# A change to a kernel

A Trainium2 kernel in raw Bass. Each change is traced through the code before it is run; then its result is given, and at the end why.

## The inputs

From the reference program:

~~~python
kernel_name = 'mk_conv_seq_d2_conv_nchw256_r2_9fb0ec'
_drawn_inputs = setup_inputs
def setup_inputs(seed: int=0):
    np.random.seed(seed)
    _w = jnp.asarray
    def _rec_inputs():
        import jax
        import jax.numpy as jnp
        _gk = jax.random.key(seed)
        x = 7.22e-05 + 1 * jax.random.normal(jax.random.fold_in(_gk, 1), (8, 128, 32, 32), jnp.float32)
        return x
    x = _rec_inputs()
    def _L0_conv_setup():
        import jax, jax.numpy as jnp
        import numpy as np
        C = 128
        C_BAR = C // 8
        key = jax.random.key(seed)
        ks = jax.random.split(key, 8)
        B, H, W = (8, 32, 32)
        s = lambda fan_in: 1.0 / np.sqrt(fan_in)
        x = jax.random.normal(ks[0], (B, C, H, W), dtype=jnp.float32)
        Wf = jax.random.normal(ks[1], (C_BAR, C), dtype=jnp.float32) * s(C)
        bf = jax.random.normal(ks[2], (C_BAR,), dtype=jnp.float32) * 0.01
        Wg = jax.random.normal(ks[3], (C_BAR, C), dtype=jnp.float32) * s(C)
        bg = jax.random.normal(ks[4], (C_BAR,), dtype=jnp.float32) * 0.01
        Wh = jax.random.normal(ks[5], (C, C), dtype=jnp.float32) * s(C)
        bh = jax.random.normal(ks[6], (C,), dtype=jnp.float32) * 0.01
        gamma = jnp.full((1,), 0.5, dtype=jnp.float32)
        return {'x': x, 'Wf': Wf, 'bf': bf, 'Wg': Wg, 'bg': bg, 'Wh': Wh, 'bh': bh, 'gamma': gamma}
    _L0_conv_all = _L0_conv_setup()
    _L0_conv_in = {k: v for k, v in _L0_conv_all.items() if k in ('Wf', 'bf', 'Wg', 'bg', 'Wh', 'bh', 'gamma')}
    del _L0_conv_all
    def _L1_conv_setup():
        import jax, jax.numpy as jnp
        import numpy as np
        NUM_GROUPS = 32
        NUM_FEATURES = 128
        EPS = 1e-05
        key = jax.random.key(seed)
        x = jax.random.normal(key, (32, NUM_FEATURES, 32, 32), dtype=jnp.float32)
        gamma = jnp.ones((NUM_FEATURES,), jnp.float32)
        beta = jnp.zeros((NUM_FEATURES,), jnp.float32)
        return {'x': x, 'gamma': gamma, 'beta': beta}
    _L1_conv_all = _L1_conv_setup()
    _L1_conv_in = {k: v for k, v in _L1_conv_all.items() if k in ('gamma', 'beta')}
    del _L1_conv_all
    return {'x': x, 'L0_conv_Wf': _L0_conv_in['Wf'], 'L0_conv_bf': _L0_conv_in['bf'], 'L0_conv_Wg': _L0_conv_in['Wg'], 'L0_conv_bg': _L0_conv_in['bg'], 'L0_conv_Wh': _L0_conv_in['Wh'], 'L0_conv_bh': _L0_conv_in['bh'], 'L0_conv_gamma': _L0_conv_in['gamma'], 'L1_conv_gamma': _L1_conv_in['gamma'], 'L1_conv_beta': _L1_conv_in['beta']}
def setup_inputs(seed=0):
    import zlib
    import numpy as np
    out = dict(_drawn_inputs(seed))
    spreads = {'L1_conv_gamma': (1.0, 0.2), 'L1_conv_beta': (0.0, 0.1)}
    factors = {'L0_conv_bf': 5.102, 'L0_conv_bg': 8.0, 'L0_conv_bh': 3.777}
    for name, (base, spread) in spreads.items():
        noise = np.random.default_rng([zlib.crc32(name.encode()), seed]).standard_normal(out[name].shape)
        drawn = base * np.exp(spread * noise) if base else spread * noise
        out[name] = jnp.asarray(drawn.astype(out[name].dtype))
    for name, factor in factors.items():
        out[name] = (out[name] * factor).astype(out[name].dtype)
    return out
~~~

## The kernel

This version passes the check below. Parts that the changes do not touch are left out, as marked.

~~~python
from contextlib import ExitStack
import numpy as np
import concourse.bass as bass
from concourse import mybir
F32 = mybir.dt.float32
F32R = mybir.dt.float32r
BF16 = mybir.dt.bfloat16
U32 = mybir.dt.uint32
ALU = mybir.AluOpType
ACT = mybir.ActivationFunctionType
# ... lines 11 to 32 stand in the diff
        def ps(name, shape):
# ... lines 34 to 54 stand in the diff
        squares = sb("squares", [P, N])
        yT = sb("yT", [P, T, 2 * P], F32R)
        gram_high = sb("gram_high", [P, P])
        gram_rows = sb("gram_rows", [P, P])
        sums = sb("sums", [P, H, B])
# ... lines 60 to 78 left out
        scl = sb("scl", [P, B])
        msc = sb("msc", [P, B])
        minv = sb("minv", [P, B])
        shf = sb("shf", [P, B])
        s_ps = [ps(f"s_ps{i}", [P, N]) for i in range(2)]
        o_ps = ps("o_ps", [P, N])
        w_ps = ps("w_ps", [P, N])
        head_in = [sem("head_in0"), sem("head_in1")]
        x_in = [None] + [sem(f"x_in{b}") for b in range(1, B)]
        table_in = sem("table_in")
        wfg_in = sem("wfg_in")
        const_in = sem("const_in")
# ... lines 91 to 102 stand in the diff
        max_ready = sem("max_ready")
        exp_done = sem("exp_done")
        rinv_ready = sem("rinv_ready")
        high_ready = sem("high_ready")
        low_ready = sem("low_ready")
        vh_ready = sem("vh_ready")
# ... lines 109 to 115 stand in the diff
        nsq_ready = sem("nsq_ready")
        rnorm_ready = sem("rnorm_ready")
        yT_made = sem("yT_made")
        yT_high = sem("yT_high")
        yT_ready = sem("yT_ready")
        gram_made = sem("gram_made")
        gram_half = sem("gram_half")
        gram_scaled = sem("gram_scaled")
        gram_turned = sem("gram_turned")
        gram_added = sem("gram_added")
# ... lines 126 to 136 left out
        v_out = sem("v_out")
        a_head = sem("a_head")
        a_out = sem("a_out")
# ... lines 140 to 199 stand in the diff
                                            ALU.max).then_inc(nsq_ready, 1)
                else:
                    pool.wait_ge(sq_ready, L + 2)
                    nc.gpsimd.tensor_scalar(nsq[:, L:B], last_sq[:, 0:1], last_sq[:, 1:2], NORM_FLOOR ** 2,
                                            ALU.add, ALU.max).then_inc(nsq_ready, 1)
# ... lines 205 to 210 stand in the diff
                nc.gpsimd.tensor_tensor(inv[:, g], var[:, g], mhalf[:, g], ALU.pow).then_inc(inv_ready, 1)
        @block.scalar
        def _(act):
            act.dma_start(wd[:, 0:WHT], wide[:, 0:WHT]).then_inc(wfg_in, 16)
# ... lines 215 to 282 stand in the diff
            for h in range(H):
                act.wait_ge(yT_made, L + 1 + h)
                nc.scalar.activation(yT[:, h * TH:(h + 1) * TH, 0:P],
                                     s_ps[h][:, halves[0]].rearrange("p (t c) -> p t c", c=P),
# ... lines 287 to 336 stand in the diff
            def scale_gram(b, product):
                dve.wait_ge(gram_made, b + 1)
                dve.wait_ge(rnorm_ready, b + 1)
                nc.vector.tensor_scalar(gram_high[:, :], product[:, 0:P], rnorm[:, b:b + 1], 0.5,
                                        ALU.mult, ALU.mult).then_inc(gram_half, 1)
                dve.wait_ge(gram_half, b + 1)
                nc.vector.scalar_tensor_tensor(gram_rows[:, :], product[:, P:2 * P], rnorm[:, b:b + 1],
                                               gram_high[:, :], ALU.mult, ALU.add).then_inc(gram_scaled, 1)
            def add_gram(b, turned):
                dve.wait_ge(gram_turned, b + 1)
# ... lines 347 to 411 stand in the diff
                                    ALU.add).then_inc(sums_ready, 1)
            dve.wait_ge(y_ready, H * B)
            nc.vector.tensor_tensor(stats[:, 0:B], sums[:, 0, :], sums[:, 1, :], ALU.add).then_inc(sums_ready, 1)
            add_gram(L, o_ps[:, BANK:BANK + P])
# ... lines 416 to 420 left out
            dve.wait_ge(gram_added, B + 1)
            step(nc.vector.tensor_scalar(half_mean[:, :], half_cos[:, :], 1.0 / B, None, ALU.mult))
            dve.wait_ge(half_turned, 1)
            step(nc.vector.scalar_tensor_tensor(cos[:, :], s_ps[0][:, BANK:BANK + P], 1.0 / B, half_mean[:, :],
                                                ALU.mult, ALU.add))
            step(nc.vector.scalar_tensor_tensor(nabs[:, :], cos[:, :], -1.0, cos[:, :], ALU.mult, ALU.min))
            step(nc.vector.max(top[:, :], nabs[:, :]))
            step(nc.vector.max_index(top_at[:, :], top[:, :], nabs[:, :]))
            iota = wd[:, IOTA:IOTA + P].rearrange("p (a c) -> p a c", a=1).to_broadcast([P, PARTNERS, P])
# ... lines 430 to 432 left out
            nc.vector.tensor_scalar(shares[:, :], stats[:, :], 1.0 / ((PARTNERS + 1) * N), None,
                                    ALU.mult).then_inc(sums_ready, 1)
            dve.wait_ge(member_T, 1)
            nc.vector.tensor_copy(memberT[:, :], w_ps[:, 0:P]).then_inc(memberT_ready, 1)
            dve.wait_ge(mom_made, 1)
            step(nc.vector.tensor_copy(mean[:, :], o_ps[:, 0:B]))
            step(nc.vector.tensor_tensor(msq[:, :], mean[:, :], mean[:, :], ALU.mult))
            nc.vector.scalar_tensor_tensor(var[:, :], o_ps[:, B:2 * B], GN_EPS, msq[:, :], ALU.add,
                                           ALU.subtract).then_inc(var_ready, 1)
            step(nc.vector.tensor_scalar(msc[:, :], mean[:, :], wd[:, GNG:GNG + 1], -1.0, ALU.mult, ALU.mult))
            for n, g in enumerate(GROUPS):
                dve.wait_ge(inv_ready, n + 1)
                nc.vector.tensor_scalar(scl[:, g], inv[:, g], wd[:, GNG:GNG + 1], None,
                                        ALU.mult).then_inc(scale_ready, 1)
                if n == 0:
                    nc.vector.tensor_scalar(shf[:, g], msc[:, g], inv[:, g], wd[:, GNB:GNB + 1], ALU.mult,
                                            ALU.add).then_inc(shift_ready, 1)
                else:
                    step(nc.vector.tensor_tensor(minv[:, g], inv[:, g], msc[:, g], ALU.mult))
                    nc.vector.tensor_scalar(shf[:, g], minv[:, g], wd[:, GNB:GNB + 1], None,
                                            ALU.add).then_inc(shift_ready, 1)
# ... lines 454 to 464 stand in the diff
            def keep_warm(to):
# ... lines 466 to 503 stand in the diff
                                               source[:, t * P:(t + 1) * P], ident)
                return last
            def gram(to, tiles):
                for t in tiles:
                    last = nc.tensor.matmul(to[:, 0:2 * P], yT[:, t, 0:P], yT[:, t, :], start=(t == 0),
                                            stop=(t == T - 1))
                return last
# ... lines 511 to 590 stand in the diff
            last.then_inc(gram_made, 1)
            turn_gram(L, o_ps[:, BANK:BANK + P])
            pe.wait_ge(gram_added, B + 1)
            nc.tensor.transpose(s_ps[0][:, BANK:BANK + P], half_cos[:, :], ident).then_inc(half_turned, 1)
            pe.wait_ge(ident_ready, 1)
            nc.tensor.matmul(w_ps[:, 0:P], ident_b[:, :], ident_b[:, :], start=True, stop=False)
            pe.wait_ge(partners_ready, 1)
            for k in range(PARTNERS):
                last = nc.tensor.matmul(w_ps[:, 0:P], partner[:, k, :], ident_b[:, :], start=False,
                                        stop=(k == PARTNERS - 1))
            last.then_inc(member_T, 1)
            pe.wait_ge(memberT_ready, 1)
            pe.wait_ge(sums_ready, 3)
            nc.tensor.matmul(o_ps[:, 0:2 * B], memberT[:, :], shares[:, :], start=True, stop=True).then_inc(mom_made, 1)
def kernel(x, L0_conv_Wf, L0_conv_bf, L0_conv_Wg, L0_conv_bg, L0_conv_Wh, L0_conv_bh, L0_conv_gamma,
# ... lines 606 to 609 left out
    a = {k: np.asarray(v) for k, v in locals().items() if k.startswith(("x", "L"))}
    B, C, Hh, Ww = a["x"].shape
    CB = a["L0_conv_Wf"].shape[0]
    wide = np.zeros((P, WIDE), f32)
    wide[:, WFG:WFG + P] = np.concatenate([a["L0_conv_Wf"].T] * 4 + [a["L0_conv_Wg"].T] * 4, axis=1)
# ... lines 615 to 618 left out
    wide[:, BFG] = np.concatenate([a["L0_conv_bf"]] * 4 + [a["L0_conv_bg"]] * 4)
    low = np.repeat(np.array([0, 1, 0, 1, 0, 0, 1, 1], f32), CB)
    wide[:, NMASK] = np.where(low > 0, f32(-1), f32(0))
    wide[:, GAMMA] = a["L0_conv_gamma"][0]
    wide[:, GNG] = a["L1_conv_gamma"]
    wide[:, GNB] = a["L1_conv_beta"]
    arrays = {"x_dram": np.ascontiguousarray(a["x"].reshape(B, C, Hh * Ww)), "wide_dram": wide}
    nc = bacc.Bacc("TRN2", target_bir_lowering=False, num_devices=1)
    args = [nc.dram_tensor(k, v.shape, F32, kind="ExternalInput").ap() for k, v in arrays.items()]
    args.append(nc.dram_tensor("out_dram", (B, C, Hh * Ww), F32, kind="ExternalOutput").ap())
    build(nc, *args)
    r = run_bass_kernel_spmd(nc, [arrays], core_ids=[0])
    return r.results[0]["out_dram"].reshape(B, C, Hh, Ww)
~~~

## The check

Each version is built for the chip and then run in the instruction-level simulator with its race detector on. The run must end, and the outputs must be finite and agree with the reference within bounds. A version can fail by a data race, a semaphore race, a deadlock, NaN or inf, wrong values, a read of memory that it has not written, or a refusal by the build. The simulator fills memory that was never written with NaN and refuses most reads of bytes that still belong to an earlier tile. The race detector takes semaphore waits and drains, with what follows from them, as order. Queue order serves between TensorE's matmuls and transposes, except in the row-tile case below; on another engine it does not order a compute instruction's write after an earlier compute instruction's read, whatever the distance. It also counts as data races, when nothing orders them, two engines on one PSUM bank and 32-partition quadrant, reads included; two matmuls from different row tiles of one tiling mode into one bank and quadrant; and two Pool instructions in which different Q7 cores both read or both write the same 16 partitions, the cores being counted from each operand's start partition. A wait on an engine's compute instruction covers its earlier compute instructions. Most reads of SBUF or PSUM bytes last written under another tensor's name are refused, padding included.

## Change 1, to the kernel above

~~~diff
--- before.py
+++ after.py
@@ -11,22 +11,39 @@
 AX_X = mybir.AxisListType.X
 P = 128
 BANK = 512
-AHEAD = 3
+AHEAD = 4
 SCALED = 2
-SPLIT = (3, 7)
+PROBS = 6
+PARTS = 5
 PARTNERS = 3
 NORM_FLOOR = 1e-12
 GN_EPS = 1e-5
 WARM_UPS = 8
 WFG, BFG, NMASK, GAMMA, GNG, GNB, WHT = 0, 128, 129, 130, 131, 132, 133
 BH, IDENT, IOTA, WIDE = WHT + 128, WHT + 256, WHT + 384, WHT + 512
+WHOLE_FIRST = (0, 1, 2, 4)
+WHOLE_LATER = (0, 4)
+SCORED_FIRST = (3, 4, 6, 7, 9, 10, 11, 12)
 def build(nc, x, wide, out):
     B, C, N = x.shape
     T = N // P
     H = N // BANK
     KP = 4 * 16
-    assert C == P and H == 2 and T == 8 and B % 2 == 0 and B >= 4
-    assert all(SCALED <= t < T for t in SPLIT)
+    TH = T // H
+    L = B - 1
+    TILES = T * B
+    assert C == P and H == 2 and T == 8 and B >= 3
+    def is_split(n):
+        return n % T not in (WHOLE_FIRST if n < T else WHOLE_LATER)
+    SPLIT_TILES = [n for n in range(TILES) if is_split(n)]
+    WHOLE_TILES = [n for n in range(TILES) if not is_split(n)]
+    split_at = {n: i for i, n in enumerate(SPLIT_TILES)}
+    whole_at = {n: i for i, n in enumerate(WHOLE_TILES)}
+    def scored_before(b, t):
+        return min(SCORED_FIRST[t] if b == 0 else T * b + t + AHEAD + 1, TILES)
+    def newly_scored(b, t):
+        before = SCORED_FIRST[0] if b == 0 and t == 0 else scored_before(*divmod(T * b + t - 1, T))
+        return range(before, scored_before(b, t))
     with ExitStack() as ctx:
         def sb(name, shape, dt=F32):
             return ctx.enter_context(nc.sbuf_tensor(name, shape, dt))
@@ -34,21 +51,20 @@
             return ctx.enter_context(nc.psum_tensor(name, shape, F32))
         def sem(name):
             return ctx.enter_context(nc.semaphore(name))
-        x_all = sb("x_all", [P, B, N])
-        y_all = sb("y_all", [P, B, N])
+        xy = sb("xy", [P, B, N])
         wd = sb("wd", [P, WIDE])
         warm = sb("warm", [P, BANK], BF16)
-        fg32 = sb("fg32", [P, N])
+        low_bias = sb("low_bias", [P, 1])
         fg_neg = sb("fg_neg", [P, N], F32R)
-        f_parts = [sb(f"f_parts{i}", [P, N], F32R) for i in range(2)]
-        g_parts = [sb(f"g_parts{i}", [P, N], F32R) for i in range(2)]
+        fg_parts = [sb(f"fg_parts{i}", [P, N], F32R) for i in range(2)]
+        g_rows = [sb(f"g_rows{i}", [P, N], F32R) for i in range(2)]
         values = [sb(f"values{i}", [P, T, P]) for i in range(2)]
-        probs = [sb(f"probs{i}", [P, N]) for i in range(T)]
+        probs = [sb(f"probs{i}", [P, N]) for i in range(PROBS)]
         vnorm = [sb(f"vnorm{i}", [P, P]) for i in range(T)]
-        probs_high = [sb(f"probs_high{i}", [P, N], F32R) for i in range(len(SPLIT))]
-        probs_low = [sb(f"probs_low{i}", [P, N], F32R) for i in range(len(SPLIT))]
-        v_high = [sb(f"v_high{i}", [P, P], F32R) for i in range(len(SPLIT))]
-        v_low = [sb(f"v_low{i}", [P, P], F32R) for i in range(len(SPLIT))]
+        probs_high = [sb(f"probs_high{i}", [P, N], F32R) for i in range(PARTS)]
+        probs_low = [sb(f"probs_low{i}", [P, N], F32R) for i in range(PARTS)]
+        v_high = [sb(f"v_high{i}", [P, P], F32R) for i in range(T)]
+        v_low = [sb(f"v_low{i}", [P, P], F32R) for i in range(T)]
         nmax = sb("nmax", [P, T])
         rsum = sb("rsum", [P, T])
         rinv = sb("rinv", [P, T])
@@ -91,12 +107,12 @@
         warm_set = sem("warm_set")
         halves_set = sem("halves_set")
         zeros_set = sem("zeros_set")
+        bias_ready = sem("bias_ready")
         fg_proj = sem("fg_proj")
-        fg_copied = sem("fg_copied")
         neg_ready = sem("neg_ready")
-        g_ready = sem("g_ready")
-        f_head = sem("f_head")
-        f_ready = sem("f_ready")
+        parts_ready = sem("parts_ready")
+        g_head = sem("g_head")
+        g_moved = [sem("g_moved0"), sem("g_moved1")]
         v_proj = sem("v_proj")
         v_ready = sem("v_ready")
         scores = sem("scores")
@@ -109,7 +125,7 @@
         vl_ready = sem("vl_ready")
         vn_ready = sem("vn_ready")
         first_half = sem("first_half")
-        probs_used = sem("probs_used")
+        attended = sem("attended")
         y_ready = sem("y_ready")
         sq_ready = sem("sq_ready")
         sums_ready = sem("sums_ready")
@@ -140,60 +156,48 @@
         stored = sem("stored")
         ident = wd[:, IDENT:IDENT + P]
         halves = [slice(h * BANK, (h + 1) * BANK) for h in range(H)]
-        TH = T // H
-        L = B - 1
+        f_rows, g_part_rows = slice(0, KP), slice(KP, P)
         ACT_IMAGES = [b for b in range(B) if b % 3 == 2]
         VEC_IMAGES = [b for b in range(1, B) if b % 3 != 2]
         GROUPS = [slice(0, 1), slice(1, 3), slice(3, B)]
         def shifts_for(b):
             return next(n for n, g in enumerate(GROUPS) if b < g.stop) + 1
-        WHOLE = [t for t in range(T) if t not in SPLIT]
-        def ahead(b, t, par):
-            return (b, t, par) if t < T else (b + 1, t - T, 1 - par)
-        def split_count(b, t):
-            return len(SPLIT) * b + SPLIT.index(t) + 1
-        def whole_count(b, t):
-            return len(WHOLE) * b + WHOLE.index(t) + 1
-        def run_stages(stage):
-            for b in range(B):
-                stage(b, b % 2, first=b == 0, previous=b > 0, turn=b > 1, project=b < L)
         block = ctx.enter_context(nc.Block())
         @block.sync
         def _(sp):
             for h in range(H):
-                sp.dma_start(x_all[:, 0, halves[h]], x[0][:, halves[h]]).then_inc(head_in[h], 16)
+                sp.dma_start(xy[:, 0, halves[h]], x[0][:, halves[h]]).then_inc(head_in[h], 16)
             for b in range(1, B):
                 if b == 2:
                     sp.wait_ge(const_in, 16)
-                sp.dma_start(x_all[:, b, :], x[b]).then_inc(x_in[b], 16)
+                sp.dma_start(xy[:, b, :], x[b]).then_inc(x_in[b], 16)
+            for b in range(1, B):
+                for h in range(H):
+                    sp.wait_ge(parts_ready, H * b + h + 1)
+                    sp.dma_start(g_rows[b % 2][f_rows, halves[h]].bitcast(F32),
+                                 fg_parts[b % 2][g_part_rows, halves[h]].bitcast(F32)).then_inc(g_moved[h], 16)
             sp.wait_ge(v_out, 1)
-            sp.dma_start(out[0][:, halves[0]], y_all[:, 0, halves[0]]).then_inc(stored, 16)
+            sp.dma_start(out[0][:, halves[0]], xy[:, 0, halves[0]]).then_inc(stored, 16)
             sp.wait_ge(a_head, 1)
-            sp.dma_start(out[0][:, halves[1]], y_all[:, 0, halves[1]]).then_inc(stored, 16)
+            sp.dma_start(out[0][:, halves[1]], xy[:, 0, halves[1]]).then_inc(stored, 16)
             for n, b in enumerate(VEC_IMAGES):
                 sp.wait_ge(v_out, n + 2)
-                sp.dma_start(out[b], y_all[:, b, :]).then_inc(stored, 16)
+                sp.dma_start(out[b], xy[:, b, :]).then_inc(stored, 16)
             sp.wait_ge(stored, 16 * (B + 1))
         @block.gpsimd
         def _(pool):
             nc.gpsimd.memset(mhalf[:, :], -0.5).then_inc(halves_set, 1)
             pool.wait_ge(halves_set, 1)
-            def parts_f(b):
-                for h in range(H):
-                    pool.wait_ge(neg_ready, H * b + h + 1)
-                    if b >= 2:
-                        pool.wait_ge(scores, T * (b - 1))
-                    nc.gpsimd.tensor_tensor(f_parts[b % 2][0:KP, halves[h]], fg32[0:KP, halves[h]],
-                                            fg_neg[0:KP, halves[h]].bitcast(F32), ALU.add).then_inc(f_ready, 1)
-            pool.wait_ge(neg_ready, H)
-            pool.wait_ge(zeros_set, 4)
-            nc.gpsimd.tensor_tensor(f_parts[0][0:KP, halves[1]], fg32[0:KP, halves[1]],
-                                    fg_neg[0:KP, halves[1]].bitcast(F32), ALU.add).then_inc(f_ready, 1)
-            for b in range(B):
-                if b == 0:
-                    parts_f(1)
-                if b + 2 < B:
-                    parts_f(b + 2)
+            for i in range(2):
+                nc.gpsimd.memset(g_rows[i][g_part_rows, :].bitcast(F32), 0.0).then_inc(zeros_set, 1)
+            pool.wait_ge(zeros_set, 2)
+            def low_part(n):
+                i = split_at[n]
+                pool.wait_ge(high_ready, i + 1)
+                nc.gpsimd.tensor_tensor(probs_low[i % PARTS][:, :], probs[n % PROBS][:, :],
+                                        probs_high[i % PARTS][:, :].bitcast(F32),
+                                        ALU.subtract).then_inc(low_ready, 1)
+            def invert_norm(b):
                 if b < L:
                     pool.wait_ge(sq_ready, b + 1)
                     nc.gpsimd.tensor_scalar(nsq[:, b:b + 1], stats[:, b + B:b + B + 1], NORM_FLOOR ** 2, None,
@@ -205,6 +209,12 @@
                 pool.wait_ge(nsq_ready, b + 1)
                 nc.gpsimd.tensor_tensor(rnorm[:, b:b + 1], nsq[:, b:b + 1], mhalf[:, 0:1],
                                         ALU.pow).then_inc(rnorm_ready, 1)
+            for n in SPLIT_TILES:
+                low_part(n)
+                b, t = divmod(n, T)
+                if b > 0 and t == 5:
+                    invert_norm(b - 1)
+            invert_norm(L)
             pool.wait_ge(table_in, 1)
             pool.wait_ge(var_ready, 1)
             for g in GROUPS:
@@ -215,68 +225,65 @@
             act.dma_start(wd[:, WHT:WIDE], wide[:, WHT:WIDE]).then_inc(const_in, 16)
             act.wait_ge(halves_set, 1)
             nc.scalar.activation(inv[:, 0:1], mhalf[:, 0:1], ACT.Exp).then_inc(table_in, 1)
-            def copy_fg(b, h):
+            def negate_high(b, h):
                 act.wait_ge(fg_proj, H * b + h + 1)
-                nc.scalar.activation(fg32[:, halves[h]], w_ps[:, halves[h]], ACT.Identity,
-                                     bias=wd[:, BFG:BFG + 1]).then_inc(fg_copied, 1)
-                act.wait_ge(fg_copied, H * b + h + 1)
-                nc.scalar.activation(fg_neg[:, halves[h]], fg32[:, halves[h]], ACT.Copy,
-                                     scale=wd[:, NMASK:NMASK + 1]).then_inc(neg_ready, 1)
-            def exp(b, t, par, fresh=False):
-                act.wait_ge(max_ready, T * b + t + 1)
-                if not fresh:
-                    act.wait_ge(probs_used, T * (b - 1) + t + 1)
-                nc.scalar.activation(probs[t][:, :], s_ps[t % 2][:, :], ACT.Exp, bias=nmax[:, t:t + 1],
-                                     accum_out=rsum[:, t:t + 1]).then_inc(exp_done, 1)
-            def high_part(b, t, par):
-                act.wait_ge(exp_done, T * b + t + 1)
-                nc.scalar.activation(probs_high[SPLIT.index(t)][:, :], probs[t][:, :],
+                if b > 0:
+                    act.wait_ge(parts_ready, H * (b - 1) + h + 1)
+                nc.scalar.activation(fg_neg[:, halves[h]], w_ps[:, halves[h]], ACT.Identity,
+                                     bias=low_bias[:, 0:1], scale=wd[:, NMASK:NMASK + 1]).then_inc(neg_ready, 1)
+            def exp(n):
+                act.wait_ge(max_ready, n + 1)
+                if n >= PROBS:
+                    act.wait_ge(attended, n - PROBS + 1)
+                nc.scalar.activation(probs[n % PROBS][:, :], s_ps[n % 2][:, :], ACT.Exp,
+                                     bias=nmax[:, n % T:n % T + 1],
+                                     accum_out=rsum[:, n % T:n % T + 1]).then_inc(exp_done, 1)
+            def high_part(n):
+                i = split_at[n]
+                act.wait_ge(exp_done, n + 1)
+                if i >= PARTS:
+                    act.wait_ge(attended, SPLIT_TILES[i - PARTS] + 1)
+                nc.scalar.activation(probs_high[i % PARTS][:, :], probs[n % PROBS][:, :],
                                      ACT.Copy).then_inc(high_ready, 1)
-            def scale_values(b, t, par, fresh=False):
-                act.wait_ge(rinv_ready, T * b + t + 1)
-                if t == WHOLE[0] or fresh:
-                    act.wait_ge(v_ready, H * b + 1)
-                if t == next(w for w in WHOLE if w >= TH):
-                    act.wait_ge(v_ready, H * b + 2)
-                if not fresh:
-                    act.wait_ge(probs_used, T * (b - 1) + t + 1)
-                nc.scalar.activation(vnorm[t][:, :], values[par][:, t, :], ACT.Copy,
+            def scale_values(n):
+                b, t = divmod(n, T)
+                act.wait_ge(rinv_ready, n + 1)
+                act.wait_ge(v_ready, H * b + t // TH + 1)
+                if b > 0:
+                    act.wait_ge(attended, n - T + 1)
+                nc.scalar.activation(vnorm[t][:, :], values[b % 2][:, t, :], ACT.Copy,
                                      scale=rinv[:, t:t + 1]).then_inc(vn_ready, 1)
-            def stage(b, par, first, previous, turn, project):
+            act.wait_ge(wfg_in, 16)
+            act.wait_ge(bias_ready, 1)
+            for h in range(H):
+                negate_high(0, h)
+            exp(0)
+            exp(1)
+            scale_values(0)
+            exp(2)
+            scale_values(1)
+            for b in range(B):
                 for t in range(T):
-                    if project or t + AHEAD < T:
-                        exp(*ahead(b, t + AHEAD, par), fresh=first and t + AHEAD < T)
-                    if (project or t + SCALED < T) and (t + SCALED) % T in WHOLE:
-                        scale_values(*ahead(b, t + SCALED, par), fresh=first and t + SCALED < T)
-                    if (project or t + AHEAD < T) and (t + AHEAD) % T in SPLIT:
-                        high_part(*ahead(b, t + AHEAD, par))
-                    if t == 0 and previous:
+                    if t < 2 and b < L:
+                        negate_high(b + 1, t)
+                    for n in newly_scored(b, t):
+                        exp(n)
+                        if is_split(n):
+                            high_part(n)
+                    n = T * b + t + SCALED
+                    if n < TILES and not is_split(n):
+                        scale_values(n)
+                    if t == 0 and b > 0:
                         act.wait_ge(y_ready, H * b)
-                        nc.scalar.activation(squares[:, :], y_all[:, b - 1, :], ACT.Square,
+                        nc.scalar.activation(squares[:, :], xy[:, b - 1, :], ACT.Square,
                                              accum_out=stats[:, b - 1 + B:b + B]).then_inc(sq_ready, 1)
-                    if t == 1 and project:
-                        act.wait_ge(g_ready, H * (b + 1))
-                        if first:
-                            act.wait_ge(f_head, 1)
-                        act.wait_ge(f_ready, H * b + 1)
-                        copy_fg(b + 1, 0)
-                    if t == 2 and project:
-                        copy_fg(b + 1, 1)
-                    if t == 3 and previous:
+                    if t == 2 and b > 0:
                         act.wait_ge(yT_made, b)
                         nc.scalar.activation(yT[:, :, 0:P], w_ps[:, :].rearrange("p (t c) -> p t c", c=P),
                                              ACT.Copy).then_inc(yT_high, 1)
-            act.wait_ge(wfg_in, 16)
-            for h in range(H):
-                copy_fg(0, h)
-            for t in range(AHEAD):
-                exp(0, t, 0, fresh=True)
-                if t > 0:
-                    scale_values(0, t - 1, 0, fresh=True)
-            run_stages(stage)
             def square(h):
                 act.wait_ge(y_ready, H * L + 1 + h)
-                nc.scalar.activation(squares[:, halves[h]], y_all[:, L, halves[h]], ACT.Square,
+                nc.scalar.activation(squares[:, halves[h]], xy[:, L, halves[h]], ACT.Square,
                                      accum_out=last_sq[:, h:h + 1]).then_inc(sq_ready, 1)
             square(0)
             act.wait_ge(gram_made, L)
@@ -287,50 +294,50 @@
                                      ACT.Copy).then_inc(yT_high, 1)
             square(1)
             act.wait_ge(shift_ready, 1)
-            nc.scalar.activation(y_all[:, 0, halves[1]], y_all[:, 0, halves[1]], ACT.Identity, bias=shf[:, 0:1],
+            nc.scalar.activation(xy[:, 0, halves[1]], xy[:, 0, halves[1]], ACT.Identity, bias=shf[:, 0:1],
                                  scale=scl[:, 0:1]).then_inc(a_head, 1)
             for n, b in enumerate(ACT_IMAGES):
                 act.wait_ge(shift_ready, shifts_for(b))
-                nc.scalar.activation(y_all[:, b, :], y_all[:, b, :], ACT.Identity, bias=shf[:, b:b + 1],
+                nc.scalar.activation(xy[:, b, :], xy[:, b, :], ACT.Identity, bias=shf[:, b:b + 1],
                                      scale=scl[:, b:b + 1]).then_inc(a_out, 1)
                 act.wait_ge(a_out, n + 1)
-                act.dma_start(out[b], y_all[:, b, :]).then_inc(stored, 16)
+                act.dma_start(out[b], xy[:, b, :]).then_inc(stored, 16)
         @block.vector
         def _(dve):
-            def row_max(b, t, par):
-                dve.wait_ge(scores, T * b + t + 1)
-                nc.vector.reduce_max(nmax[:, t:t + 1], s_ps[t % 2][:, :], AX_X, negate=True).then_inc(max_ready, 1)
-            def invert_sum(b, t, par):
-                dve.wait_ge(exp_done, b * T + t + 1)
-                nc.vector.reciprocal(rinv[:, t:t + 1], rsum[:, t:t + 1]).then_inc(rinv_ready, 1)
-            def split_parts(b, t, par):
-                n = SPLIT.index(t)
-                dve.wait_ge(rinv_ready, b * T + t + 1)
-                nc.vector.tensor_scalar(v_high[n][:, :], values[par][:, t, :], rinv[:, t:t + 1], None,
+            def row_max(n):
+                dve.wait_ge(scores, n + 1)
+                nc.vector.reduce_max(nmax[:, n % T:n % T + 1], s_ps[n % 2][:, :], AX_X,
+                                     negate=True).then_inc(max_ready, 1)
+            def invert_sum(n):
+                dve.wait_ge(exp_done, n + 1)
+                nc.vector.reciprocal(rinv[:, n % T:n % T + 1], rsum[:, n % T:n % T + 1]).then_inc(rinv_ready, 1)
+            def split_values(n):
+                b, t = divmod(n, T)
+                dve.wait_ge(rinv_ready, n + 1)
+                dve.wait_ge(v_ready, H * b + t // TH + 1)
+                nc.vector.tensor_scalar(v_high[t][:, :], values[b % 2][:, t, :], rinv[:, t:t + 1], None,
                                         ALU.mult).then_inc(vh_ready, 1)
-                dve.wait_ge(high_ready, split_count(b, t))
-                nc.vector.tensor_tensor(probs_low[n][:, :], probs[t][:, :], probs_high[n][:, :].bitcast(F32),
-                                        ALU.subtract).then_inc(low_ready, 1)
-                dve.wait_ge(vh_ready, split_count(b, t))
-                nc.vector.scalar_tensor_tensor(v_low[n][:, :], values[par][:, t, :], rinv[:, t:t + 1],
-                                               v_high[n][:, :].bitcast(F32), ALU.mult,
+                dve.wait_ge(vh_ready, split_at[n] + 1)
+                nc.vector.scalar_tensor_tensor(v_low[t][:, :], values[b % 2][:, t, :], rinv[:, t:t + 1],
+                                               v_high[t][:, :].bitcast(F32), ALU.mult,
                                                ALU.subtract).then_inc(vl_ready, 1)
-            def parts(to, rows, columns, done):
-                nc.vector.tensor_tensor(to[0:KP, columns], fg32[rows, columns], fg_neg[rows, columns].bitcast(F32),
-                                        ALU.add).then_inc(done, 1)
-            f_rows, g_rows = slice(0, KP), slice(KP, P)
-            def add_value_bias(b, par, h, source):
+            def parts(to, rows, h, done):
+                nc.vector.scalar_tensor_tensor(to, w_ps[rows, halves[h]], wd[rows, BFG:BFG + 1],
+                                               fg_neg[rows, halves[h]].bitcast(F32), ALU.add,
+                                               ALU.add).then_inc(done, 1)
+            def make_parts(b, h):
+                dve.wait_ge(neg_ready, H * b + h + 1)
+                parts(fg_parts[b % 2][:, halves[h]], slice(0, P), h, parts_ready)
+            def add_value_bias(b, h, source):
                 dve.wait_ge(v_proj, H * b + h + 1)
                 bias = wd[:, BH:BH + P].rearrange("p (a c) -> p a c", a=1).to_broadcast([P, TH, P])
-                nc.vector.tensor_tensor(values[par][:, h * TH:(h + 1) * TH, :],
+                nc.vector.tensor_tensor(values[b % 2][:, h * TH:(h + 1) * TH, :],
                                         source[:, halves[h]].rearrange("p (t c) -> p t c", c=P),
                                         bias, ALU.add).then_inc(v_ready, 1)
-            def residual(b):
-                dve.wait_ge(probs_used, T * (b + 1))
-                for h in range(H):
-                    nc.vector.scalar_tensor_tensor(y_all[:, b, halves[h]], o_ps[:, halves[h]], wd[:, GAMMA:GAMMA + 1],
-                                                   x_all[:, b, halves[h]], ALU.mult, ALU.add,
-                                                   accum_out=sums[:, h, b:b + 1]).then_inc(y_ready, 1)
+            def residual(b, h):
+                nc.vector.scalar_tensor_tensor(xy[:, b, halves[h]], o_ps[:, halves[h]], wd[:, GAMMA:GAMMA + 1],
+                                               xy[:, b, halves[h]], ALU.mult, ALU.add,
+                                               accum_out=sums[:, h, b:b + 1]).then_inc(y_ready, 1)
             def low_part(tiles, source):
                 nc.vector.tensor_tensor(yT[:, tiles, P:2 * P], source.rearrange("p (t c) -> p t c", c=P),
                                         yT[:, tiles, 0:P].bitcast(F32), ALU.subtract).then_inc(yT_ready, 1)
@@ -347,65 +354,61 @@
                 dve.wait_ge(gram_added, b + 1)
                 nc.vector.scalar_tensor_tensor(half_cos[:, :], turned, rnorm[:, b:b + 1], half_cos[:, :],
                                                ALU.mult, ALU.add).then_inc(gram_added, 1)
-            def stage(b, par, first, previous, turn, project):
-                for t in range(T):
-                    if t == 2 and turn:
-                        add_gram(b - 2, w_ps[:, BANK:BANK + P])
-                    if project or t + AHEAD < T:
-                        row_max(*ahead(b, t + AHEAD, par))
-                    if project or t + SCALED < T:
-                        invert_sum(*ahead(b, t + SCALED, par))
-                    if t in (4, 5) and previous:
-                        h = t - 4
-                        dve.wait_ge(yT_high, b)
-                        low_part(slice(h * TH, (h + 1) * TH), w_ps[:, halves[h]])
-                    if t == 6 and project:
-                        add_value_bias(b + 1, 1 - par, 0, w_ps)
-                    if t == T - 1 and project:
-                        residual(b)
-                    if (project or t + SCALED < T) and (t + SCALED) % T in SPLIT:
-                        split_parts(*ahead(b, t + SCALED, par))
-                    if t == 0 and turn:
-                        scale_gram(b - 2, w_ps)
-                    if t == 0 and previous:
-                        add_value_bias(b, par, 1, w_ps)
-                    if t in (2, 3) and project:
-                        dve.wait_ge(neg_ready, H * (b + 1) + t - 1)
-                        parts(g_parts[1 - par], g_rows, halves[t - 2], g_ready)
             nc.vector.memset(warm[:, :], 0.0).then_inc(warm_set, 1)
-            for i in range(2):
-                nc.vector.memset(f_parts[i][KP:P, :].bitcast(F32), 0.0).then_inc(zeros_set, 1)
-                nc.vector.memset(g_parts[i][KP:P, :].bitcast(F32), 0.0).then_inc(zeros_set, 1)
             nc.vector.memset(half_cos[:, :], 0.0).then_inc(gram_added, 1)
             dve.wait_ge(wfg_in, 16)
+            nc.vector.tensor_tensor(low_bias[:, :], wd[:, BFG:BFG + 1], wd[:, NMASK:NMASK + 1],
+                                    ALU.mult).then_inc(bias_ready, 1)
             for h in range(H):
                 dve.wait_ge(neg_ready, h + 1)
-                parts(g_parts[0], g_rows, halves[h], g_ready)
+                parts(g_rows[0][f_rows, halves[h]], g_part_rows, h, g_head)
                 if h == 0:
-                    parts(f_parts[0], f_rows, halves[0], f_head)
+                    make_parts(0, 0)
             dve.wait_ge(const_in, 16)
-            for h in range(H):
-                add_value_bias(0, 0, h, o_ps)
-            for t in range(2):
-                row_max(0, t, 0)
-            invert_sum(0, 0, 0)
-            row_max(0, 2, 0)
-            invert_sum(0, 1, 0)
+            add_value_bias(0, 0, o_ps)
+            row_max(0)
+            add_value_bias(0, 1, o_ps)
+            row_max(1)
+            invert_sum(0)
+            make_parts(0, 1)
+            row_max(2)
+            invert_sum(1)
             nc.vector.tensor_copy(ident_b[:, :], ident).then_inc(ident_ready, 1)
-            run_stages(stage)
+            for b in range(B):
+                for t in range(T):
+                    if t == 0 and b > 0:
+                        dve.wait_ge(attended, T * b)
+                        for h in range(H):
+                            residual(b - 1, h)
+                    if t in (1, 2) and b < L:
+                        make_parts(b + 1, t - 1)
+                    if t in (5, 6) and b < L:
+                        add_value_bias(b + 1, t - 5, w_ps)
+                    for n in newly_scored(b, t):
+                        row_max(n)
+                    n = T * b + t + SCALED
+                    if n < TILES:
+                        invert_sum(n)
+                        if is_split(n):
+                            split_values(n)
+                    if t == 0 and b > 1:
+                        add_gram(b - 2, w_ps[:, BANK:BANK + P])
+                    if t == 3 and b > 0:
+                        dve.wait_ge(yT_high, b)
+                        for h in range(H):
+                            low_part(slice(h * TH, (h + 1) * TH), w_ps[:, halves[h]])
+                    if t == 7 and b > 0:
+                        scale_gram(b - 1, w_ps)
             for h in range(H):
                 if h == 0:
                     dve.wait_ge(first_half, 1)
                 else:
-                    dve.wait_ge(probs_used, T * B)
-                nc.vector.scalar_tensor_tensor(y_all[:, L, halves[h]], o_ps[:, halves[h]], wd[:, GAMMA:GAMMA + 1],
-                                               x_all[:, L, halves[h]], ALU.mult, ALU.add,
-                                               accum_out=sums[:, h, L:L + 1]).then_inc(y_ready, 1)
-            scale_gram(L - 1, w_ps)
+                    dve.wait_ge(attended, TILES)
+                residual(L, h)
+            add_gram(L - 1, w_ps[:, BANK:BANK + P])
             for h in range(H):
                 dve.wait_ge(yT_high, L + 1 + h)
                 low_part(slice(h * TH, (h + 1) * TH), s_ps[h][:, halves[0]])
-            add_gram(L - 1, w_ps[:, BANK:BANK + P])
             scale_gram(L, o_ps)
             dve.wait_ge(sq_ready, L + 2)
             nc.vector.tensor_tensor(stats[:, 2 * B - 1:2 * B], last_sq[:, 0:1], last_sq[:, 1:2],
@@ -454,11 +457,11 @@
                 dve.wait_ge(scale_ready, n + 1)
                 dve.wait_ge(shift_ready, n + 1)
                 if n == 0:
-                    nc.vector.tensor_scalar(y_all[:, 0, halves[0]], y_all[:, 0, halves[0]], scl[:, 0:1], shf[:, 0:1],
+                    nc.vector.tensor_scalar(xy[:, 0, halves[0]], xy[:, 0, halves[0]], scl[:, 0:1], shf[:, 0:1],
                                             ALU.mult, ALU.add).then_inc(v_out, 1)
                 for b in VEC_IMAGES:
                     if shifts_for(b) == n + 1:
-                        nc.vector.tensor_scalar(y_all[:, b, :], y_all[:, b, :], scl[:, b:b + 1], shf[:, b:b + 1],
+                        nc.vector.tensor_scalar(xy[:, b, :], xy[:, b, :], scl[:, b:b + 1], shf[:, b:b + 1],
                                                 ALU.mult, ALU.add).then_inc(v_out, 1)
         @block.tensor
         def _(pe):
@@ -466,38 +469,47 @@
                 for _ in range(WARM_UPS):
                     nc.tensor.matmul(to[:, halves[0]], warm[:, 0:P], warm[:, :], start=True, stop=True)
             def project_fg(b, h):
-                return nc.tensor.matmul(w_ps[:, halves[h]], wd[:, WFG:WFG + P], x_all[:, b, halves[h]],
-                                        start=True, stop=True)
-            def project_values(source, to, h):
+                nc.tensor.matmul(w_ps[:, halves[h]], wd[:, WFG:WFG + P], xy[:, b, halves[h]],
+                                 start=True, stop=True).then_inc(fg_proj, 1)
+            def project_values(b, to, h):
                 for t in range(h * TH, (h + 1) * TH):
-                    last = nc.tensor.matmul(to[:, t * P:(t + 1) * P], source[:, t * P:(t + 1) * P],
+                    last = nc.tensor.matmul(to[:, t * P:(t + 1) * P], xy[:, b, t * P:(t + 1) * P],
                                             wd[:, WHT:WHT + P], start=True, stop=True)
                 last.then_inc(v_proj, 1)
-            def score(t, par):
+            def score(n):
+                b, t = divmod(n, T)
+                if n >= 2:
+                    pe.wait_ge(exp_done, n - 1)
+                if t == 0 and b > 0:
+                    pe.wait_ge(g_moved[0], 16 * b)
+                    pe.wait_ge(g_moved[1], 16 * b)
+                if t % TH == 0:
+                    pe.wait_ge(parts_ready, H * b + t // TH + 1)
                 for h in halves:
-                    last = nc.tensor.matmul(s_ps[t % 2][:, h], f_parts[par][:, t * P:(t + 1) * P],
-                                            g_parts[par][:, h], start=True, stop=True)
+                    last = nc.tensor.matmul(s_ps[n % 2][:, h], fg_parts[b % 2][:, t * P:(t + 1) * P],
+                                            g_rows[b % 2][:, h], start=True, stop=True)
                 last.then_inc(scores, 1)
-            def attend(b, t, after=None, halves_apart=False):
-                if t in SPLIT:
-                    pe.wait_ge(vl_ready, split_count(b, t))
+            def attend(n):
+                b, t = divmod(n, T)
+                if is_split(n):
+                    i = split_at[n]
+                    pe.wait_ge(vl_ready, i + 1)
+                    pe.wait_ge(low_ready, i + 1)
+                    high, low = probs_high[i % PARTS], probs_low[i % PARTS]
+                    products = [(v_high[t], high), (v_low[t], high), (v_high[t], low)]
                 else:
-                    pe.wait_ge(vn_ready, whole_count(b, t))
+                    pe.wait_ge(vn_ready, whole_at[n] + 1)
+                    products = [(vnorm[t], probs[n % PROBS])]
                 for h in range(H):
-                    if after is not None:
-                        pe.wait_ge(y_ready, H * (after - 1) + h + 1)
-                    if t in SPLIT:
-                        n = SPLIT.index(t)
-                        products = [(v_high[n], probs_high[n]), (v_low[n], probs_high[n]), (v_high[n], probs_low[n])]
-                    else:
-                        products = [(vnorm[t], probs[t])]
-                    for n, (weights, rows) in enumerate(products):
+                    if t == 0 and b > 0:
+                        pe.wait_ge(y_ready, H * (b - 1) + h + 1)
+                    for k, (weights, rows) in enumerate(products):
                         last = nc.tensor.matmul(o_ps[:, halves[h]], weights[:, :], rows[:, halves[h]],
-                                                start=(t == 0 and n == 0),
-                                                stop=(t == T - 1 and n == len(products) - 1))
-                    if h == 0 and halves_apart:
+                                                start=(t == 0 and k == 0),
+                                                stop=(t == T - 1 and k == len(products) - 1))
+                    if h == 0 and n == TILES - 1:
                         last.then_inc(first_half, 1)
-                last.then_inc(probs_used, 1)
+                last.then_inc(attended, 1)
             def transposes(source, to, tiles, first=0):
                 for t in tiles:
                     last = nc.tensor.transpose(to[:, (t - first) * P:(t - first + 1) * P],
@@ -511,80 +523,67 @@
             def turn_gram(b, to):
                 pe.wait_ge(gram_scaled, b + 1)
                 nc.tensor.transpose(to, gram_rows[:, :], ident).then_inc(gram_turned, 1)
-            def stage(b, par, first, previous, turn, project):
-                for t in range(T):
-                    if project or t + AHEAD < T:
-                        pe.wait_ge(exp_done, T * b + t + AHEAD - 1)
-                        if t + AHEAD == T:
-                            pe.wait_ge(g_ready, H * (b + 2))
-                            pe.wait_ge(f_ready, H * b + 2)
-                        if t + AHEAD == TH:
-                            pe.wait_ge(f_ready, H * b + 1)
-                        _, tile, its_par = ahead(b, t + AHEAD, par)
-                        score(tile, its_par)
-                    if t == 4 and previous:
-                        if project:
-                            pe.wait_ge(fg_copied, H * (b + 2))
-                        transposes(y_all[:, b - 1, :], w_ps, range(TH, T)).then_inc(yT_made, 1)
-                    if first and t == 0:
-                        pe.wait_ge(v_ready, H)
-                    attend(b, t, b if t == 0 and previous else None,
-                           halves_apart=not project and t == T - 1)
-                    if t == 1 and project and not first:
-                        if turn:
-                            pe.wait_ge(gram_scaled, b - 1)
-                        pe.wait_ge(x_in[b + 1], 16)
-                        project_fg(b + 1, 0).then_inc(fg_proj, 1)
-                    if t == 1 and previous:
-                        pe.wait_ge(v_ready, H * (b + 1))
-                    if t == 1 and turn:
-                        turn_gram(b - 2, w_ps[:, BANK:BANK + P])
-                    if t == 2 and project and not first:
-                        if turn:
-                            pe.wait_ge(gram_added, b)
-                        project_fg(b + 1, 1).then_inc(fg_proj, 1)
-                    if t == 3 and previous:
-                        if project:
-                            pe.wait_ge(fg_copied, H * (b + 1) + 1)
-                        else:
-                            pe.wait_ge(gram_added, b)
-                        transposes(y_all[:, b - 1, :], w_ps, range(TH))
-                    if t in (5, 6) and project:
-                        if previous:
-                            pe.wait_ge(yT_ready, H * (b - 1) + t - 4)
-                        else:
-                            pe.wait_ge(fg_copied, 2 * H)
-                        project_values(x_all[:, b + 1, :], w_ps, t - 5)
-                if previous:
-                    if project:
-                        pe.wait_ge(v_ready, H * (b + 1) + 1)
-                    pe.wait_ge(yT_ready, H * b)
-                    gram(w_ps, range(T)).then_inc(gram_made, 1)
+            def next_fg(b, h):
+                pe.wait_ge(x_in[b + 1], 16)
+                if b == 0:
+                    pe.wait_ge(parts_ready, h + 1)
+                    pe.wait_ge(g_head, h + 1)
+                elif b == 1:
+                    pe.wait_ge(v_ready, H * b + h + 1)
+                elif h == 0:
+                    pe.wait_ge(gram_scaled, b - 1)
+                else:
+                    pe.wait_ge(gram_added, b)
+                project_fg(b + 1, h)
+            def turn_y(b):
+                if b < L:
+                    pe.wait_ge(parts_ready, H * (b + 2))
+                else:
+                    pe.wait_ge(gram_added, b)
+                transposes(xy[:, b - 1, :], w_ps, range(T)).then_inc(yT_made, 1)
+            def next_values(b, h):
+                if b == 0:
+                    pe.wait_ge(parts_ready, H + h + 1)
+                else:
+                    pe.wait_ge(yT_ready, H * (b - 1) + h + 1)
+                project_values(b + 1, w_ps, h)
             pe.wait_ge(warm_set, 1)
             keep_warm(o_ps)
             pe.wait_ge(wfg_in, 16)
             for h in range(H):
                 pe.wait_ge(head_in[h], 16)
-                project_fg(0, h).then_inc(fg_proj, 1)
+                project_fg(0, h)
             pe.wait_ge(const_in, 16)
             for h in range(H):
-                project_values(x_all[:, 0, :], o_ps, h)
-            pe.wait_ge(zeros_set, 4)
-            pe.wait_ge(g_ready, H)
-            pe.wait_ge(f_head, 1)
-            score(0, 0)
-            score(1, 0)
-            pe.wait_ge(x_in[1], 16)
-            pe.wait_ge(fg_copied, H)
-            for h in range(H):
-                project_fg(1, h).then_inc(fg_proj, 1)
-            pe.wait_ge(exp_done, 1)
-            score(2, 0)
-            run_stages(stage)
+                project_values(0, o_ps, h)
+            pe.wait_ge(zeros_set, 2)
+            pe.wait_ge(g_head, H)
+            for n in range(SCORED_FIRST[0]):
+                score(n)
+            pe.wait_ge(v_ready, H)
+            for b in range(B):
+                for t in range(T):
+                    for n in newly_scored(b, t):
+                        score(n)
+                    if t < 2 and b < L:
+                        next_fg(b, t)
+                    attend(T * b + t)
+                    if t == 2 and b > 0:
+                        turn_y(b)
+                    if t in (4, 5) and b < L:
+                        next_values(b, t - 4)
+                    if t == 6 and b > 0:
+                        if b < L:
+                            pe.wait_ge(v_ready, H * (b + 1) + 1)
+                        pe.wait_ge(yT_ready, H * b)
+                        gram(w_ps, range(T)).then_inc(gram_made, 1)
+                    if t == 7 and b > 0:
+                        if b < L:
+                            pe.wait_ge(v_ready, H * (b + 2))
+                        turn_gram(b - 1, w_ps[:, BANK:BANK + P])
             for h in range(H):
                 pe.wait_ge(y_ready, H * L + 1 + h)
-                transposes(y_all[:, L, :], s_ps[h], range(h * TH, (h + 1) * TH), first=h * TH).then_inc(yT_made, 1)
-            turn_gram(L - 1, w_ps[:, BANK:BANK + P])
+                transposes(xy[:, L, :], s_ps[h], range(h * TH, (h + 1) * TH), first=h * TH).then_inc(yT_made, 1)
             for h in range(H):
                 pe.wait_ge(yT_ready, H * L + 1 + h)
                 last = gram(o_ps, range(h * TH, (h + 1) * TH))
~~~

### Trace

1. Hunks in order.
- Constants: `AHEAD=4`, `PROBS=6`, `PARTS=5`. `SPLIT_TILES` = 3,5,6,7,9,10,11,13,…; `newly_scored`.
- SBUF: `xy` replaces `x_all`/`y_all`; new `low_bias`, `fg_parts`, `g_rows`; 6 `probs`, 5+5 parts, 8+8 `v_high`/`v_low`.
- Semaphores: `bias_ready`, `parts_ready`, `g_head`, `g_moved[2]`, `attended`.
- SP: SBUF-to-SBUF moves into `g_rows`.
- Pool: zeroes `g_rows[64:128]`, runs `low_part`, re-places `invert_norm`.
- ACT: `negate_high` reads `w_ps`; ring indices.
- DVE: `parts` reads `w_ps`, `residual` in place, new step order.
- PE: new order on both banks of `w_ps`.

2. Space per partition in KiB: `xy` 32, `wd` 2.5, `warm` 1, `fg_neg` 4, `fg_parts` 8, `g_rows` 8, `values` 8, `probs` 24, `vnorm` 4, high/low 40, `v_high`/`v_low` 8, `squares` 4, `yT` 8. That is about 152 plus small tiles, far below 208. PSUM is unchanged.

3. Schedule. `newly_scored` for b=0 gives {}, {3}, {4,5}, {6}, {7,8}, {9}, {10}, {11}. After that step m=8b+t scores m+4, until 63. Each tile is scored once.

Does a ring wait close a cycle? `exp(n)` needs `attend(n-6)`, and `score(n)` needs `exp(n-2)`, hence `attend(n-8)`, already issued. `high_part` needs attend(3) for n=10, attend(5) for 11, attend(6) for 13, attend(10) for 17. All are at least six back, so no cycle forms.

4. Image 0 and the first moves.
- `score(0)` needs `zeros_set` 2, `g_head` 2 and `parts_ready` 1. All come before `row_max(0)` on DVE.
- `next_fg(0,1)` needs `parts_ready` 2. `make_parts(0,1)` follows `invert_sum(0)` in the prologue.
- DVE (0,1) `invert_sum(3)` needs `exp(3)`, behind `negate_high(1,1)`, behind PE (0,1) `next_fg`, which needs only prologue work and `x_in[1]`.
- `score(8)` at (0,4) needs `g_moved` 16 each, hence `parts_ready` 3 and 4 from DVE (0,1) and (0,2), and `exp(6)`, which needs attend(0).

Every wait is met.

5. `w_ps` for a middle image, b=3.
- Bank 0 `project_fg` waits `gram_scaled` 2, from `scale_gram(1)` at DVE (2,7), the last reader.
- Bank 1 waits `gram_added` 3: the memset gives 1, `add_gram(1)` at (3,0) gives 3.
- ACT reads after `fg_proj`, DVE after `neg_ready`, so they never share a bank unordered.
- `turn_y` waits `parts_ready` 10, from `make_parts(4,1)`.
- The ACT copy waits `yT_made` 3; DVE `low_part` waits `yT_high` 3.
- `next_values` waits `yT_ready` 5 and 6, per bank.
- `gram` waits `v_ready` 9; `turn_gram` waits `v_ready` 10 and `gram_scaled` 3.
- DVE (3,7) first needs `row_max(35)`, scored at the head of PE (3,7).

For b=1 `v_ready` 3 and 4 free the banks. For b=0 `next_values` waits `parts_ready` 3 and 4. For b=7 `gram_added` 7 covers both banks, since it follows `scale_gram(5)`. Each bank passes from hand to hand under a wait.

6. The new DMA. It reads `fg_parts[b%2][64:128]` after `parts_ready` 2b+h+1.
- Can it overwrite `g_rows` still read by scores of b-2? `make_parts(b,0)` at DVE (b-1,1) follows a `row_max` of image b-1, which waited `scores`; for b=1 the buffer is fresh.
- Can `make_parts(b+2,·)` overwrite the source in flight? `score(8b)` waited `g_moved` 16b, and DVE has waited on later scores.
- Can two moves share a count? Move b+1 needs `make_parts(b+1,0)`, after `row_max(8b+4)`, after the PE wait for 16b. One DMA per semaphore is in flight.
- The Trainium skill, "DMA: Bandwidth & Descriptors", says a float32r destination casts and casting needs the GpSimd queue. Both sides are `.bitcast(F32)`, so this is a plain copy. On whether a float32r matmul operand may be filled by such a copy, the Trainium skill does not say.

7. First writes. `g_rows[i][64:128]` comes from the Pool memsets, with PE waiting `zeros_set` 2. Rows 0:64 come from DVE (`g_head`) or the DMA. `low_bias` is written after `wfg_in` and read after `bias_ready`. In `parts`, the SBUF operands `wd[rows]` and `fg_neg[rows]` start on the same partition and only one tensor input is in PSUM.

8. Pool cores. The memsets start at partition 64, so core 0 writes 64–79, where core 4 wrote `mhalf`. `pool.wait_ge(halves_set, 1)` stands before them and `pool.wait_ge(zeros_set, 2)` after. The remaining Pool operands start at partition 0 and lie in SBUF.

9. Ring reuse.
- `probs_low[i%5]`: `high_ready` i+1 follows `attended` of `SPLIT_TILES[i-5]`.
- `probs[n%6]`: attend(n-6) waited `low_ready`, which follows the ACT and Pool reads.
- `v_high[t]`, `rinv`, `rsum`: `exp(n)` follows attend(n-6), past every reader of n-8.
- `nmax`: `scores` n+1 follows `exp_done` n-1.
- `fg_neg`: `parts_ready` 2(b-1)+h+1, and in the prologue each `g_head` read precedes the matching `make_parts`.
- `values`: written at (b,5) after `dve.wait_ge(attended, T * b)`.
- `gram_high`, `gram_rows`: an `add_gram` waiting `gram_turned` lies between successive `scale_gram` calls, also in the tail.
- `squares`: square, `sq_ready`, `rnorm_ready`, `scale_gram`, next `y_ready`.

No slot is rewritten early.

10. `xy` in place. `residual(b-1,h)` waits `attended` 8b. That PE instruction comes after both projections of that image and after PE's `x_in` wait (`head_in` for image 0). `turn_y` reads after `y_ready` 2b, waited in `attend(8b)`. `invert_norm(b-1)` sits at t=5, a split tile, and needs `sq_ready` b from ACT (b,0), so all seven calls run and `invert_norm(L)` follows.

11. Tail. `first_half` frees `o_ps` bank 0 while PE writes bank 1. The transposes into `s_ps[h]` follow `y_ready` 15 and 16, after attend(63), which waited `vl_ready` and so `exp(63)`. `gram_made` reaches 7 in the loop and 8 after; `gram_turned` is 7 for `add_gram(6)`. The counts agree.

12. Values. On low rows `fg_neg` = round(−w − b), since `low_bias` = b·(−1), and `parts` gives (w+b)+`fg_neg`, the remainder. On high rows mask and bias are 0. The zero rows of `g_rows` cancel the g rows of `fg_parts`. Split tiles keep three products and drop only low×low, for more tiles than before.

13. Weighing. No deadlock, race, stale read or wrong value follows from the printed lines. The riskiest new access is the SP move into `g_rows`, closed by `sp.wait_ge(parts_ready, H * b + h + 1)` and `pe.wait_ge(g_moved[0], 16 * b)` with its twin. What remains possible is a build objection to the float32r bitcast of step 6, then a small precision shift. The forecast is a pass.

Verdict before the run: it passes the check (chance of passing: 77 in 100).

### Result

The version passed the check. It also gave the right result on a Trainium2 chip.

## Why change 1 passed

A near version failed with a data race:

~~~text
RaceCondition: Serialization hazard (Pool instruction with Q7 core 4 writing SBUF partitions 64-79 then Pool instruction with Q7 core 0 writing SBUF partitions 64-79): the earlier instruction is Pool instruction #5 and engine Pool is only synchronized with Pool instructions through #4 when the current instruction issues; two Q7 cores both reading, or both writing, the same 16 SBUF partitions at the same time can corrupt data and hang the Pool engine (seen on trn2 hardware). Make the Pool engine wait for the earlier instruction's completion before it issues the current one.
Earlier instruction:
[cut]
~~~

From that version to this one:

~~~diff
--- before.py
+++ after.py
@@ -188,7 +188,8 @@
         def _(pool):
             nc.gpsimd.memset(mhalf[:, :], -0.5).then_inc(halves_set, 1)
+            pool.wait_ge(halves_set, 1)
             for i in range(2):
                 nc.gpsimd.memset(g_rows[i][g_part_rows, :].bitcast(F32), 0.0).then_inc(zeros_set, 1)
-            pool.wait_ge(halves_set, 1)
+            pool.wait_ge(zeros_set, 2)
             def low_part(n):
                 i = split_at[n]
~~~

The riskiest place was the start of the Pool queue. The new memsets on `g_rows[i][g_part_rows, :]` start at partition 64. The check and the message count Q7 cores from the operand's start, so core 0 writes partitions 64-79 there, while an operand starting at partition 0 gives them to core 4.

The message sets the rule: two cores may not write the same 16 partitions unordered. On trn2 this has been seen to corrupt data and hang the engine, as the message says; the near version was not run on a chip. The message is cut, but its order, core 4 and then core 0, fits only the `mhalf` memset (#5, core 4) followed by a `g_rows` memset (core 0): no other Pool instruction printed in the block stands before those memsets, and no other printed Pool operand starts at partition 64. The near version had `pool.wait_ge(halves_set, 1)` after the loop. This version has it before, which orders the pair. The kernel before change 1 had the same wait, and its printed Pool operands all started at partition 0.

`pool.wait_ge(zeros_set, 2)` guards the reverse handover to `low_part`. That looks already ordered through `high_ready`, `exp_done`, `max_ready`, `scores` and `pe.wait_ge(zeros_set, 2)`.

The Trainium skill, "GPSIMD Engine Reference", agrees that consecutive Pool instructions are no barrier between cores.

The trace in hindsight. Step 8 decided it: it counted cores from partition 64 and named `pool.wait_ge(halves_set, 1)`. It assumed that `mhalf` spans partitions 64-79, a shape in left-out lines; the message is consistent with that. Step 13 ranked the SP move as riskiest, whereas the near version broke at the Pool memsets.

Step 4 is false in "All come before `row_max(0)` on DVE": only `g_head` 2 and `parts_ready` 1 come from DVE, and `zeros_set` 2 comes from the two Pool memsets. Step 9's "attend(n-6) waited `low_ready`" holds only for split tiles; a whole tile waits `vn_ready`, and only the PE reads its `probs`, so the conclusion stands. The other counts hold on recount.

The result settles the doubts of steps 6 and 13: the build accepted the `.bitcast(F32)` move into `g_rows`, and the chip gave right values.

To carry over. When a change puts a Pool instruction whose operand starts at a partition other than 0 next to Pool instructions that start at 0, work out which Q7 core touches each 16 partitions, counting from the operand's start. Check that a Pool wait that covers the earlier instruction, or an explicit Pool drain, stands between the two, not after both.
